# A change to a kernel

A Trainium2 kernel in raw Bass for eight cores. Each change is traced through the code before it is run; then its result is given, and at the end why.

## The inputs

From the reference program:

~~~python
kernel_name = 'mk_prb_d1_jaxref_1024_3d6b6d'
def setup_inputs(seed: int = 0):
    np.random.seed(seed)
    _w = jnp.asarray
    def _L0_attn_setup():
        import jax, jax.numpy as jnp
        import numpy as np
        D_K = 128
        key = jax.random.key(seed)
        ks = jax.random.split(key, 5)
        B, T, D = (4, 2048, 1024)
        scale = 0.02
        return {'x': jax.random.normal(ks[0], (B, T, D), dtype=jnp.float32), 'Wq': jax.random.normal(ks[1], (D, D_K), dtype=jnp.float32) * scale, 'Wk': jax.random.normal(ks[2], (D, D_K), dtype=jnp.float32) * scale, 'Wv': jax.random.normal(ks[3], (D, D_K), dtype=jnp.float32) * scale, 'Wo': jax.random.normal(ks[4], (D_K, D), dtype=jnp.float32) * scale}
    _L0_attn_in = _L0_attn_setup()
    def _L0_ffn_setup():
        import jax, jax.numpy as jnp
        import numpy as np
        B, S, D_MODEL, D_FF = (4, 2048, 1024, 4096)
        def _quantum_transform(hidden, theta, w_real, w_imag):
            imag = w_imag * jnp.sin(theta + hidden * 0.1)
            quantum_phase = jnp.cos(theta) * w_real + jnp.sin(theta) * w_imag
            return hidden + quantum_phase * imag * 0.1
        key = jax.random.key(seed)
        ks = jax.random.split(key, 8)
        return {'x': jax.random.normal(ks[0], (B, S, D_MODEL), dtype=jnp.float32), 'W1': jax.random.normal(ks[1], (D_MODEL, D_FF), dtype=jnp.float32) * (1.0 / np.sqrt(D_MODEL)), 'b1': jnp.zeros((D_FF,), dtype=jnp.float32), 'quantum_phases': jax.random.normal(ks[2], (D_FF,), dtype=jnp.float32) * (2.0 * np.pi), 'quantum_weights_real': jax.random.normal(ks[3], (D_FF,), dtype=jnp.float32) * 0.1, 'quantum_weights_imag': jax.random.normal(ks[4], (D_FF,), dtype=jnp.float32) * 0.1, 'W2': jax.random.normal(ks[5], (D_FF, D_MODEL), dtype=jnp.float32) * (1.0 / np.sqrt(D_FF)), 'b2': jnp.zeros((D_MODEL,), dtype=jnp.float32)}
    _L0_ffn_in = _L0_ffn_setup()
    _d = {
        "L0_attn_x": _L0_attn_in["x"],
        "L0_attn_Wq": _L0_attn_in["Wq"],
        "L0_attn_Wk": _L0_attn_in["Wk"],
        "L0_attn_Wv": _L0_attn_in["Wv"],
        "L0_attn_Wo": _L0_attn_in["Wo"],
        "L0_ffn_W1": _L0_ffn_in["W1"],
        "L0_ffn_b1": _L0_ffn_in["b1"],
        "L0_ffn_quantum_phases": _L0_ffn_in["quantum_phases"],
        "L0_ffn_quantum_weights_real": _L0_ffn_in["quantum_weights_real"],
        "L0_ffn_quantum_weights_imag": _L0_ffn_in["quantum_weights_imag"],
        "L0_ffn_W2": _L0_ffn_in["W2"],
        "L0_ffn_b2": _L0_ffn_in["b2"],
    }
    _x0 = _d["L0_attn_x"]
    _d["L0_attn_x"] = jax.random.normal(jax.random.fold_in(jax.random.key(seed), 1), (16, 2048, 1024), dtype=_x0.dtype)
    del _x0
    return _d
~~~

## The kernel

This version passes the check below.

~~~python
import math
import numpy as np
import ml_dtypes
from contextlib import ExitStack
import concourse.bass as bass
import concourse.mybir as mybir
from concourse.bass_utils import run_bass_kernel_spmd
F32 = mybir.dt.float32
BF16 = mybir.dt.bfloat16
AF = mybir.ActivationFunctionType
ALU = mybir.AluOpType
AX = mybir.AxisListType
NCORE = 8
T = 2048
D = 1024
DK = 128
DFF = 4096
NSEQ = 2
NTOK = NSEQ * T
NCD = D // 128
NCF = DFF // 128
GT = 256
NG = NTOK // GT
GPS = T // GT
QSCALE = float(DK) ** -0.5
LNEPS = 1e-5
LAG = 5
NRB = 12
XBAR = 3
XBAR_TILE = 5
WARM = 140
RELU_ACT = 16
HEAD = 2
NWIDE = 6
PIECES = (1,) * 20 + (2,) * 6
NPIECE = len(PIECES)
FIRST = [sum(PIECES[:p]) for p in range(NPIECE)]
PIECE_OF = [p for p in range(NPIECE) for _ in range(PIECES[p])]
MAGIC = 1.5 * 2.0 ** 23
PI_HI = 3.140625
PI_LO = math.pi - PI_HI
class Queue:
    def __init__(self, sem):
        self.sem = sem
        self.count = 0
        self.items = []
        self.passed = {}
    def after(self, *tokens):
        for tok in tokens:
            if tok is None:
                continue
            sem, value = tok
            if self.passed.get(sem.name, 0) >= value:
                continue
            self.passed[sem.name] = value
            self.items.append(lambda e, sem=sem, value=value: e.wait_ge(sem, value))
    def do(self, fn):
        self.items.append(fn)
    def mark(self, fn):
        self.count += 1
        self.items.append(lambda e: fn(e).then_inc(self.sem, 1))
        return (self.sem, self.count)
    def run(self, engine):
        for fn in self.items:
            fn(engine)
class Landing:
    def __init__(self, sem):
        self.sem = sem
        self.n = 0
    def start(self, queue, fn):
        self.n += 16
        queue.do(lambda e: fn(e).then_inc(self.sem, 16))
        return (self.sem, self.n)
def build_nc():
    nc = bass.Bass("TRN2", target_bir_lowering=False)
    def dram(name, shape, dt=F32, kind="ExternalInput"):
        return nc.dram_tensor(name, shape, dt, kind=kind).ap()
    x_in = dram("x", [NTOK, D])
    w1 = dram("w1", [D * DFF])
    w2 = dram("w2", [DFF * D])
    wqkv = dram("wqkv", [128, 3 * NCD * DK])
    wo = dram("wo", [DK, D])
    fpar = dram("fpar", [128, 4 * NCF + 8])
    b2rep = dram("b2rep", [128, D])
    maskd = dram("maskd", [128, 128], BF16)
    idn = dram("idn", [128, 128], BF16)
    out = dram("out", [NTOK, D], kind="ExternalOutput")
    with ExitStack() as ctx:
        def sbuf(name, shape, dt=F32):
            return ctx.enter_context(nc.sbuf_tensor(name, shape, dt))
        def psum(name, shape, dt=F32):
            return ctx.enter_context(nc.psum_tensor(name, shape, dt))
        def sem(name):
            return ctx.enter_context(nc.semaphore(name))
        W1_sb = sbuf("W1_sb", [128, NCD * DFF], BF16)
        W2_sb = sbuf("W2_sb", [128, NCF * D], BF16)
        Wqkv_sb = sbuf("Wqkv_sb", [128, 3 * NCD * DK], BF16)
        Wq_sb, Wk_sb, Wv_sb = (Wqkv_sb[:, i * NCD * DK:(i + 1) * NCD * DK]
                               for i in range(3))
        Wo_sb = sbuf("Wo_sb", [128, D], BF16)
        fp_sb = sbuf("fp_sb", [128, 4 * NCF + 8])
        fc_sb = fp_sb[:, 4 * NCF:4 * NCF + 8]
        Rp_sb = sbuf("Rp_sb", [128, NCF])
        ph_sb = sbuf("ph_sb", [128, NCF])
        idn_sb = sbuf("idn_sb", [128, 128], BF16)
        mask_sb = sbuf("mask_sb", [128, 128], BF16)
        X = [sbuf(f"X{i}", [128, D]) for i in range(5)]
        xn_tm = sbuf("xn_tm", [128, D], BF16)
        xn = [sbuf(f"xn{i}", [128, NCD * GT], BF16) for i in range(3)]
        Q_fm = sbuf("Q_fm", [128, GT], BF16)
        K_fm = sbuf("K_fm", [128, T], BF16)
        V_tm = sbuf("V_tm", [128, T], BF16)
        lg = sbuf("lg", [128, T])
        pr = sbuf("pr", [128, T], BF16)
        pT = sbuf("pT", [128, T], BF16)
        diag = sbuf("diag", [128, 128], BF16)
        o_fm = [sbuf(f"o_fm{i}", [128, GT], BF16) for i in range(2)]
        rb = [sbuf(f"rb{i}", [128, GT], BF16) for i in range(NRB)]
        ss = [sbuf(f"ss{i}", [128, GT], BF16) for i in range(2)]
        u2 = [sbuf(f"u2{i}", [128, GT]) for i in range(2)]
        bn = [sbuf(f"bn{i}", [128, 12]) for i in range(2)]
        mv = [sbuf(f"mv{i}", [128, 2]) for i in range(2)]
        rs = [sbuf(f"rs{i}", [128, 2]) for i in range(2)]
        mx = sbuf("mx", [128, 8])
        sm = [sbuf(f"sm{i}", [128, 2]) for i in range(2)]
        psO = [psum(f"psO{i}", [128, 512]) for i in range(4)]
        psW = [psum(f"psW{i}", [128, 512]) for i in range(2)]
        psA = [psum(f"psA{i}", [128, 512]) for i in range(2)]
        pe = Queue(sem("s_pe"))
        dve = Queue(sem("s_dve"))
        act = Queue(sem("s_act"))
        pool = Queue(sem("s_pool"))
        sp = Queue(sem("s_sp"))
        land = lambda name: Landing(sem(name))
        l_const = land("l_const")
        l_idn = land("l_idn")
        l_mask = land("l_mask")
        l_b2 = [land(f"l_b2_{i}") for i in range(5)]
        l_w1 = [land(f"l_w1_{i}") for i in range(NPIECE)]
        l_w2 = [land(f"l_w2_{i}") for i in range(NPIECE)]
        l_wqkv = land("l_wqkv")
        l_xt = land("l_xt")
        l_pt = land("l_pt")
        l_wo = land("l_wo")
        l_x = [land(f"l_x{i}") for i in range(5)]
        l_o = [[land(f"l_o{i}{h}") for h in range(2)] for i in range(5)]
        t_x = {}
        def load_x(tile, buf, *free):
            sp.after(*free)
            t_x[tile] = l_x[buf].start(sp, lambda e: e.dma_start(
                X[buf][:], x_in[tile * 128:(tile + 1) * 128, :]))
        t_const = l_const.start(sp, lambda e: e.dma_start(fp_sb[:], fpar))
        t_idn = l_idn.start(act, lambda e: e.dma_start(idn_sb[:], idn))
        for tile in range(4):
            load_x(tile, tile)
        t_mask = l_mask.start(sp, lambda e: e.dma_start(mask_sb[:], maskd))
        t_w1, t_w2 = {}, {}
        def load_w1(p):
            cols = NCD * PIECES[p] * 128
            src = w1[FIRST[p] * 128 * D:FIRST[p] * 128 * D + 128 * cols].rearrange(
                "(p c) -> p c", p=128)
            dst = W1_sb[:, FIRST[p] * D:FIRST[p] * D + cols]
            t_w1[p] = l_w1[p].start(pool, lambda e: e.dma_start(dst, src))
        def load_w2(p):
            cols = PIECES[p] * D
            src = w2[FIRST[p] * 128 * D:FIRST[p] * 128 * D + 128 * cols].rearrange(
                "(p c) -> p c", p=128)
            dst = W2_sb[:, FIRST[p] * D:FIRST[p] * D + cols]
            t_w2[p] = l_w2[p].start(pool, lambda e: e.dma_start(dst, src))
        def w1_block(c, k):
            p = PIECE_OF[c]
            at = FIRST[p] * D + (k * PIECES[p] + c - FIRST[p]) * 128
            return W1_sb[:, at:at + 128]
        t_ones = dve.mark(lambda e: e.memset(diag[:], 1.0))
        pe.after(t_ones)
        def idle_work(n):
            for _ in range(n):
                pe.do(lambda e: e.matmul(psO[3][:, 0:128], diag[:], diag[:], start=True,
                                         stop=True, skip_group_check=True))
        idle_work(WARM)
        b1c = fp_sb[:, 0:NCF]
        thc = fp_sb[:, NCF:2 * NCF]
        wrc = fp_sb[:, 2 * NCF:3 * NCF]
        wic = fp_sb[:, 3 * NCF:4 * NCF]
        tmp = [lg[:, i * NCF:(i + 1) * NCF] for i in range(6)]
        act.do(lambda e: e.preload_act_table_set("trig_and_small"))
        def angles():
            dve.after(t_const)
            k0 = dve.mark(lambda e: e.tensor_scalar(
                tmp[0], thc, 1.0 / math.pi, MAGIC, ALU.mult, ALU.add))
            dve.after(k0)
            k1 = dve.mark(lambda e: e.tensor_scalar(
                tmp[0], tmp[0], MAGIC, None, ALU.subtract))
            dve.after(k1)
            k2 = dve.mark(lambda e: e.scalar_tensor_tensor(
                tmp[1], tmp[0], -PI_HI, thc, ALU.mult, ALU.add))
            dve.after(k2)
            k3 = dve.mark(lambda e: e.scalar_tensor_tensor(
                tmp[1], tmp[0], -PI_LO, tmp[1], ALU.mult, ALU.add))
            act.after(k3)
            act.do(lambda e: e.activation(tmp[2], tmp[1], AF.Sin))
            t_sc = act.mark(lambda e: e.activation(
                tmp[3], tmp[1], AF.Sin, bias=fc_sb[:, 0:1]))
            return t_sc
        def phases(t_sc):
            dve.after(t_sc)
            k4 = dve.mark(lambda e: e.tensor_tensor(tmp[4], tmp[3], wrc, ALU.mult))
            k5 = dve.mark(lambda e: e.tensor_tensor(tmp[5], tmp[2], wic, ALU.mult))
            dve.after(k5)
            k6 = dve.mark(lambda e: e.tensor_tensor(tmp[4], tmp[4], tmp[5], ALU.add))
            dve.after(k6)
            t_rp = dve.mark(lambda e: e.scalar_tensor_tensor(
                Rp_sb[:], tmp[4], 0.1, wic, ALU.mult, ALU.mult))
            t_ph = dve.mark(lambda e: e.scalar_tensor_tensor(
                ph_sb[:], b1c, 0.1, tmp[1], ALU.mult, ALU.add))
            return t_rp, t_ph
        bank_no = [0]
        bank_free = [None, None]
        def take_bank():
            b = bank_no[0] % 2
            bank_no[0] += 1
            return b, bank_free[b]
        t_xn = {}
        xn_buf = [g % 3 for g in range(NG)]
        t_tm_free = {}
        f1_done = {}
        ln_ix = [0]
        def ln_stats(tile, buf):
            i = ln_ix[0] % 2
            ln_ix[0] += 1
            dve.after(t_x[tile])
            dve.do(lambda e: e.bn_stats(bn[i][:, 0:6], X[buf][:, 0:512]))
            t = dve.mark(lambda e: e.bn_stats(bn[i][:, 6:12], X[buf][:, 512:1024]))
            dve.after(t)
            t = dve.mark(lambda e: e.bn_aggr(mv[i][:], bn[i][:]))
            pool.after(t)
            t = pool.mark(lambda e: e.tensor_scalar(
                rs[i][:, 0:1], mv[i][:, 1:2], LNEPS, None, ALU.add))
            pool.after(t, t_const)
            t = pool.mark(lambda e: e.tensor_tensor(
                rs[i][:, 1:2], rs[i][:, 0:1], fc_sb[:, 1:2], ALU.pow))
            return i, t
        def ln_norm(buf, st, tm, tm_key):
            i, t = st
            dve.after(t, t_tm_free.get(tm_key))
            return dve.mark(lambda e: e.tensor_scalar(
                tm, X[buf][:], mv[i][:, 0:1], rs[i][:, 1:2],
                ALU.subtract, ALU.mult))
        def ln_transpose(tile, tm, tm_key, t_norm, copier):
            g, tt = divmod(tile, 2)
            b, free = take_bank()
            ps = psA[b][:].bitcast(BF16)
            pe.after(t_norm, t_idn, free)
            for k in range(NCD):
                fn = lambda e, k=k: e.transpose(
                    ps[:, k * 128:(k + 1) * 128], tm[:, k * 128:(k + 1) * 128],
                    idn_sb[:])
                if k < NCD - 1:
                    pe.do(fn)
            t = pe.mark(fn)
            t_tm_free[tm_key] = t
            copier.after(t, f1_done[g - 3] if g >= 3 else None)
            dst = xn[xn_buf[g]][:].rearrange("p (k n) -> p k n", k=NCD)[
                :, :, tt * 128:(tt + 1) * 128]
            src = ps.rearrange("p (k n) -> p k n", k=NCD)
            t_xn[g, tt] = bank_free[b] = copier.mark(
                (lambda e: e.copy(dst, src)) if copier is act else
                (lambda e: e.tensor_copy(dst, src)))
        def ln_move(tile, t_norm):
            g, tt = divmod(tile, 2)
            dst = xn[xn_buf[g]][:].rearrange("p (k n) -> p k n", k=NCD)[
                :, :, tt * 128:(tt + 1) * 128]
            sp.after(t_norm, f1_done[g - 3] if g >= 3 else None)
            t_xn[g, tt] = t_tm_free["tm"] = l_xt.start(
                sp, lambda e: e.dma_start_transpose(dst, xn_tm[:]))
        t_q, t_k, t_v = {}, {}, {}
        def qk(g):
            b, free = take_bank()
            xg = xn[xn_buf[g]]
            pe.after(t_xn[g, 0], t_xn[g, 1], t_wqkv, free)
            for col, w in ((0, Wq_sb), (GT, Wk_sb)):
                for k in range(NCD):
                    fn = lambda e, k=k, col=col, w=w: e.matmul(
                        psA[b][:, col:col + GT], w[:, k * DK:(k + 1) * DK],
                        xg[:, k * GT:(k + 1) * GT], start=(k == 0),
                        stop=(k == NCD - 1), skip_group_check=True)
                    if col == 0 or k < NCD - 1:
                        pe.do(fn)
            t = pe.mark(fn)
            pos = (g % GPS) * GT
            act.after(t)
            t_q[g] = act.mark(lambda e: e.activation(
                Q_fm[:], psA[b][:, 0:GT], AF.Copy, scale=QSCALE))
            t_k[g] = bank_free[b] = act.mark(lambda e: e.copy(
                K_fm[:, pos:pos + GT], psA[b][:, GT:2 * GT]))
        def vv(g):
            b, free = take_bank()
            xg = xn[xn_buf[g]]
            pe.after(t_wqkv, free)
            for tt in range(2):
                for k in range(NCD):
                    fn = lambda e, k=k, tt=tt: e.matmul(
                        psA[b][:, tt * 128:(tt + 1) * 128],
                        xg[:, k * GT + tt * 128:k * GT + (tt + 1) * 128],
                        Wv_sb[:, k * DK:(k + 1) * DK], start=(k == 0),
                        stop=(k == NCD - 1), skip_group_check=True)
                    if tt == 0 or k < NCD - 1:
                        pe.do(fn)
            t = pe.mark(fn)
            pos = (g % GPS) * GT
            act.after(t)
            t_v[g] = bank_free[b] = act.mark(lambda e: e.copy(
                V_tm[:, pos:pos + GT], psA[b][:, 0:GT]))
        state = {"exp": None, "pt": None, "pv": None}
        t_max, t_exp, t_diag, t_pt, t_o = {}, {}, {}, {}, {}
        wo_done = {}
        seg_w = lambda J, si: min((J % 16 + 1) * 128 - si * 512, 512)
        n_seg = lambda J: (J % 16) // 4 + 1
        def logits(J, si):
            g, half = divmod(J, 2)
            w = seg_w(J, si)
            last = si == n_seg(J) - 1
            b, free = take_bank()
            pe.after(t_q[g], t_k[g], free)
            t = pe.mark(lambda e: e.matmul(
                psA[b][:, 0:w], Q_fm[:, half * 128:(half + 1) * 128],
                K_fm[:, si * 512:si * 512 + w], start=True, stop=True,
                skip_group_check=True))
            dve.after(t, state["exp"])
            seen = w - 128 if last else w
            if seen:
                t = dve.mark(lambda e: e.tensor_scalar(
                    lg[:, si * 512:si * 512 + seen], psA[b][:, 0:seen], 1.0, None,
                    ALU.mult, ALU.max, accum_out=mx[:, si:si + 1]))
            if last:
                own = lg[:, si * 512 + seen:si * 512 + w]
                top = si + 1 if seen else si
                dve.after(t_mask)
                t = dve.mark(lambda e: e.tensor_tensor(
                    own, psA[b][:, seen:w], mask_sb[:], ALU.add))
                dve.after(t)
                t = dve.mark(lambda e: e.tensor_reduce(
                    mx[:, top:top + 1], own, AX.X, ALU.max))
                dve.after(t)
                t_max[J] = dve.mark(lambda e: e.tensor_reduce(
                    mx[:, 5:6], mx[:, 0:top + 1], AX.X, ALU.max, negate=True))
            bank_free[b] = t
        def expo(J):
            n = (J % 16 + 1) * 128
            act.do(lambda e: e.preload_act_table_set("exp_and_others"))
            act.after(t_max[J], state["pt"])
            state["exp"] = t_exp[J] = act.mark(lambda e: e.activation(
                pr[:, 0:n], lg[:, 0:n], AF.Exp, bias=mx[:, 5:6],
                accum_out=sm[J % 2][:, 0:1]))
            act.do(lambda e: e.preload_act_table_set("trig_and_small"))
            dve.after(t_exp[J])
            t = dve.mark(lambda e: e.reciprocal(sm[J % 2][:, 1:2], sm[J % 2][:, 0:1]))
            if J >= XBAR_TILE:
                dve.after(t)
                state["exp"] = t_diag[J] = dve.mark(lambda e: e.tensor_scalar(
                    pr[:, 0:n], pr[:, 0:n], sm[J % 2][:, 1:2], None, ALU.mult))
                return
            dve.after(t, state["pt"])
            t_diag[J] = dve.mark(lambda e: e.tensor_scalar(
                diag[:], idn_sb[:], sm[J % 2][:, 1:2], None, ALU.mult))
        def probs_move(J):
            n = (J % 16 + 1) * 128
            dst = pT[:, 0:n].rearrange("p (c q) -> p c q", q=128)
            sp.after(t_diag[J], state["pv"])
            state["pt"] = t_pt[J, n_seg(J) - 1] = l_pt.start(
                sp, lambda e: e.dma_start_transpose(dst, pr[:, 0:n]))
        def probs_t(J, si):
            w = seg_w(J, si)
            b, free = take_bank()
            pe.after(t_diag[J], free)
            for c in range(w // 128):
                fn = lambda e, c=c: e.matmul(
                    psA[b][:, c * 128:(c + 1) * 128],
                    pr[:, si * 512 + c * 128:si * 512 + (c + 1) * 128],
                    diag[:], start=True, stop=True, skip_group_check=True)
                if c < w // 128 - 1:
                    pe.do(fn)
            state["pt"] = t = pe.mark(fn)
            act.after(t)
            t_pt[J, si] = bank_free[b] = act.mark(lambda e: e.copy(
                pT[:, si * 512:si * 512 + w], psA[b][:, 0:w]))
        def weighted(J):
            g, half = divmod(J, 2)
            qi = J % 16
            b, free = take_bank()
            pe.after(t_pt[J, n_seg(J) - 1], t_v[g], free)
            for c in range(qi + 1):
                fn = lambda e, c=c: e.matmul(
                    psA[b][:, 0:128], V_tm[:, c * 128:(c + 1) * 128],
                    pT[:, c * 128:(c + 1) * 128], start=(c == 0),
                    stop=(c == qi), skip_group_check=True)
                if c < qi:
                    pe.do(fn)
            state["pv"] = t = pe.mark(fn)
            act.after(t, wo_done[g - 2] if g >= 2 else None)
            t_o[J] = bank_free[b] = act.mark(lambda e: e.copy(
                o_fm[g % 2][:, half * 128:(half + 1) * 128], psA[b][:, 0:128]))
        passes = [(g, a, b) for a, b in ((0, 6), (6, 12), (12, 18), (18, 25), (25, 32))
                  for g in range(2)]
        passes += [(g, 0, NCF) for g in range(2, NG)]
        units = [(0, c) for c in range(HEAD)]
        for c in range(NCF):
            units.append((1, c))
            if c + HEAD < NCF:
                units.append((0, c + HEAD))
        units += [(g, c) for g in range(2, NG) for c in range(NCF)]
        NU = len(units)
        unit_of = {units[u]: u for u in range(NU)}
        turns = [(unit_of[g, c], c == a, c == b - 1, b == NCF)
                 for g, a, b in passes for c in range(a, b)]
        wide = psW + psO
        wide_ss = [ss[0][:], ss[1][:]] + [
            lg[:, 1536 + 128 * i:1664 + 128 * i].bitcast(BF16) for i in range(NWIDE - 2)]
        rb_free = [(i, None) for i in range(NRB)]
        rb_of, rb_ix = {}, {}
        t_sin, t_stt, t_relu = {}, {}, {}
        bank_out = [None] * 4
        res = {}
        t_res = {}
        def f1(u):
            g, c = units[u]
            xg = xn[xn_buf[g]]
            bank = wide[u] if u < NWIDE else psW[u % 2]
            sines = wide_ss[u] if u < NWIDE else ss[u % 2][:]
            old = u - NWIDE if u < NWIDE + 2 else u - 2
            pe.after(t_w1[PIECE_OF[c]], t_xn[g, 0], t_xn[g, 1], t_stt.get(old))
            for k in range(NCD):
                fn = lambda e, k=k: e.matmul(
                    bank[:, 0:GT], w1_block(c, k), xg[:, k * GT:(k + 1) * GT],
                    start=(k == 0), stop=(k == NCD - 1), skip_group_check=True)
                if k < NCD - 1:
                    pe.do(fn)
            t = pe.mark(fn)
            f1_done[g] = t
            act.after(t, t_ph, t_stt.get(old))
            t_sin[u] = act.mark(lambda e: e.activation(
                sines, bank[:, 0:GT], AF.Sin, scale=0.1, bias=ph_sb[:, c:c + 1]))
            if u >= 1:
                relu(u - 1)
            dve.after(t_sin[u], t_rp, t_relu[u - 2] if 2 <= u < RELU_ACT + 2 else None)
            t_stt[u] = dve.mark(lambda e: e.scalar_tensor_tensor(
                u2[u % 2][:], sines, Rp_sb[:, c:c + 1],
                bank[:, 0:GT], ALU.mult, ALU.add))
        def on_act(u):
            return 4 <= u < RELU_ACT and u % 2 == 0
        def relu(u):
            c = units[u][1]
            i, free = rb_free.pop(0)
            rb_of[u] = rb[i]
            if on_act(u):
                act.after(t_stt[u], free)
                t_relu[u] = act.mark(lambda e: e.activation(
                    rb_of[u][:], u2[u % 2][:], AF.Relu, bias=b1c[:, c:c + 1]))
            else:
                dve.after(t_stt[u], free)
                t_relu[u] = dve.mark(lambda e: e.tensor_scalar(
                    rb_of[u][:], u2[u % 2][:], b1c[:, c:c + 1], 0.0,
                    ALU.add, ALU.max))
            rb_ix[u] = i
        def evict(g, i, done, final):
            tt, h = divmod(i, 2)
            xt = X[res[g][tt]]
            dve.after(done, t_res[g][tt] if final else None)
            partial[g, i] = bank_out[i] = dve.mark(lambda e: e.tensor_tensor(
                xt[:, h * 512:(h + 1) * 512], psO[i][:],
                xt[:, h * 512:(h + 1) * 512], ALU.add))
            return bank_out[i]
        def store(g, i, t):
            tt, h = divmod(i, 2)
            buf = res[g][tt]
            tile = 2 * g + tt
            sp.after(t)
            return l_o[buf][h].start(sp, lambda e: e.dma_start(
                out[tile * 128:(tile + 1) * 128, h * 512:(h + 1) * 512],
                X[buf][:, h * 512:(h + 1) * 512]))
        x_free = []
        partial = {}
        def wo_share(g):
            pe.after(t_wo, t_o[2 * g], t_o[2 * g + 1])
            for i in range(4):
                tt, h = divmod(i, 2)
                fn = lambda e, i=i, tt=tt, h=h: e.matmul(
                    psO[i][:], o_fm[g % 2][:, tt * 128:(tt + 1) * 128],
                    Wo_sb[:, h * 512:(h + 1) * 512], start=False,
                    stop=False, skip_group_check=True)
                if i < 3:
                    pe.do(fn)
            wo_done[g] = pe.mark(fn)
        def f2(ns):
            us = [turns[n][0] for n in ns]
            g = units[us[0]][0]
            first, last, final = turns[ns[0]][1], turns[ns[-1]][2], turns[ns[-1]][3]
            for u in us:
                pe.after(t_relu[u], t_w2[PIECE_OF[units[u][1]]])
            for i in range(4):
                tt, h = divmod(i, 2)
                if first:
                    pe.after(bank_out[i] if ns[0] else t_stt.get(2 + i))
                for u in us:
                    c = units[u][1]
                    fn = lambda e, i=i, tt=tt, h=h, u=u, c=c: e.matmul(
                        psO[i][:], rb_of[u][:, tt * 128:(tt + 1) * 128],
                        W2_sb[:, c * D + h * 512:c * D + (h + 1) * 512],
                        start=first and u == us[0], stop=last and u == us[-1],
                        skip_group_check=True)
                    if u == us[-1] and (last or i == 3):
                        done = pe.mark(fn)
                    else:
                        pe.do(fn)
                if last:
                    t = evict(g, i, done, final)
                    if final:
                        t = store(g, i, t)
                        if h == 1:
                            buf = res[g][tt]
                            x_free.append((buf, (
                                (l_o[buf][0].sem, l_o[buf][0].n), t)))
            for u in us:
                rb_free.append((rb_ix[u], done))
            for fn in after_turn.pop(ns[-1], []):
                fn()
        plan = {}
        after_turn = {}
        def at(slot, fn):
            plan.setdefault(slot, []).append(fn)
        ln_state = {}
        def take_x(tile):
            buf, free = x_free.pop(0)
            load_x(tile, buf, *free)
            return buf
        def plan_ln(g):
            base = 32 * (g - 2)
            a, b = 2 * g, 2 * g + 1
            def load(tile):
                ln_state[tile] = 4 if tile == 4 else take_x(tile)
            def stats(tile):
                ln_state[tile] = (ln_state[tile], ln_stats(tile, ln_state[tile]))
            def norm(tile):
                buf, st = ln_state[tile]
                t = ln_norm(buf, st, xn_tm[:], "tm")
                ln_state[tile] = t
                x_free.append((buf, (t,)))
            def trans(tile):
                if tile >= 2 * XBAR:
                    ln_move(tile, ln_state[tile])
                else:
                    ln_transpose(tile, xn_tm[:], "tm", ln_state[tile], dve)
            if a == 4:
                ln_state[a] = 4
            else:
                at(base + 6, lambda: load(a))
            sa, na, lb, ta, sb, nb, tb = {
                2: (21, 22, 23, 25, 30, 31, 33), 3: (12, 13, 15, 30, 20, 33, 34),
            }.get(g, (10, 15, 15, 18, 22, 26, 27))
            at(base + sa, lambda: stats(a))
            at(base + na, lambda: norm(a))
            at(base + lb, lambda: load(b))
            at(base + ta, lambda: trans(a))
            at(base + sb, lambda: stats(b))
            at(base + nb, lambda: norm(b))
            at(base + tb, lambda: trans(b))
        def usual_lag(slot):
            return 9 if slot < 62 else LAG
        lag = {}
        def plan_tile(J, l0, e0, t0, p0):
            for si in range(n_seg(J)):
                at(l0 + si, lambda si=si: logits(J, si))
                if J < XBAR_TILE:
                    at(t0 + 2 * (si // 2), lambda si=si: probs_t(J, si))
            at(e0, lambda: expo(J))
            if J >= XBAR_TILE:
                at(e0 + 1, lambda: probs_move(J))
            at(p0, lambda: weighted(J))
            for slot, less in ((2, 2), (3, 2), (4, 1), (5, 1)):
                lag[e0 + slot] = usual_lag(e0 + slot) - less
        def plan_att(g):
            base = 32 * (g - 1)
            a, b = 2 * g, 2 * g + 1
            q0 = base + (7 if g == 3 else 3)
            at(q0, lambda: qk(g))
            at(q0 + 1, lambda: vv(g))
            for si in range(n_seg(a)):
                at(q0 + 2 + si, lambda si=si: logits(a, si))
                at(base + (16, 18, 20, 21)[si], lambda si=si: logits(b, si))
            at(base + 10, lambda: expo(a))
            at(base + 22, lambda: expo(b))
            at(base + 11, lambda: probs_move(a))
            at(base + 26, lambda: weighted(a))
            at(base + 28, lambda: probs_move(b))
            at(base + 33, lambda: weighted(b))
            few = 2 if a % 16 >= 4 else 3
            for s, e, left in ((12, 14, few), (14, 17, 3), (17, 19, 4),
                               (24, 26, few), (26, 29, 3), (29, 33, 4)):
                for slot in range(base + s, base + e):
                    lag[slot] = left
        def plan_res(g):
            base = 32 * g
            def load(tt):
                res.setdefault(g, []).append(take_x(2 * g + tt))
            for tt in range(2):
                at(base + 16 + 2 * tt, lambda tt=tt: load(tt))
                at(base + 19 + 2 * tt, lambda tt=tt: add_b2(g, tt, t_x[2 * g + tt]))
            at(base + 14, lambda: wo_share(g))
        def add_b2(g, tt, *ready):
            buf = res[g][tt]
            pool.after(*ready)
            t = l_b2[buf].start(pool, lambda e: e.dma_start(
                X[buf][:], b2rep, accum_op=ALU.add))
            t_res.setdefault(g, []).append(t)
        tms = [(xn_tm[:], "tm"), (pr[:, 0:D], "p0"), (pr[:, D:2 * D], "p1"),
               (lg[:, 1024:1536].bitcast(BF16), "lg")]
        sts, norms = {}, {}
        def norm(tile):
            norms[tile] = ln_norm(tile, sts[tile], *tms[tile])
        def stats(tile):
            sts[tile] = ln_stats(tile, tile)
        t_sc = angles()
        pool.after(t_sc)
        for p in range(4):
            load_w1(p)
        stats(0)
        load_w1(4)
        t_rp, t_ph = phases(t_sc)
        stats(1)
        load_w1(5)
        load_w1(6)
        norm(0)
        norm(1)
        ln_transpose(0, *tms[0], norms[0], act)
        idle_work(8)
        ln_transpose(1, *tms[1], norms[1], act)
        idle_work(10)
        stats(2)
        stats(3)
        norm(2)
        norm(3)
        def load_all(*pieces):
            for which, p in pieces:
                (load_w1 if which == 1 else load_w2)(p)
        load_all((2, 0), (2, 1), (2, 2), (2, 3), (2, 4), (2, 5), (1, 7), (1, 8), (1, 9),
                 (1, 10))
        t_wqkv = l_wqkv.start(pool, lambda e: e.dma_start(Wqkv_sb[:], wqkv))
        load_all((1, 11), (2, 6), (2, 7), (1, 12), (2, 8), (2, 9), (2, 10), (2, 11),
                 (1, 13), (1, 14))
        t_wo = l_wo.start(pool, lambda e: e.dma_start(Wo_sb[:], wo))
        load_all((1, 15), (1, 16), (1, 17), (2, 12), (2, 13), (1, 18), (2, 14), (2, 15),
                 (2, 16), (2, 17), (1, 19), (1, 20), (1, 21), (2, 18), (2, 19), (1, 22),
                 (2, 20), (2, 21), (2, 22), (1, 23), (1, 24), (1, 25), (2, 23), (2, 24),
                 (2, 25))
        at(0, lambda: idle_work(8))
        for tile in (2, 3):
            at(1, lambda tile=tile: ln_transpose(tile, *tms[tile], norms[tile], act))
            at(1, lambda: idle_work(16))
        at(16, lambda: load_x(4, 4, t_stt[14]))
        def first_attention():
            state["exp"] = t_rp
            dve.after(t_tm_free["lg"], t_ph)
            state["pt"] = t_tm_free["p1"]
            act.after(t_tm_free["p0"])
        res[0], res[1] = [0, 1], [2, 3]
        turn_of = {p: sum(b - a for _, a, b in passes[:p]) for p in range(11)}
        for g, p in ((0, 6), (1, 7)):
            after_turn[turn_of[p] + 2] = [lambda g=g: wo_share(g)]
            after_turn[turn_of[p + 1] - 1] = [lambda g=g: [
                add_b2(g, tt, partial[g, 2 * tt], partial[g, 2 * tt + 1])
                for tt in range(2)]]
        for g, slot in ((0, 20), (1, 28), (2, 37)):
            at(slot, lambda g=g: qk(g))
            at(slot + 1, lambda g=g: vv(g))
        at(22, first_attention)
        plan_tile(0, 22, 23, 27, 29)
        plan_tile(1, 24, 27, 31, 32)
        plan_tile(2, 33, 34, 38, 39)
        plan_tile(3, 35, 38, 42, 43)
        plan_tile(4, 40, 43, 47, 50)
        plan_tile(5, 48, 54, 58, 62)
        for slot in range(64):
            lag.setdefault(slot, usual_lag(slot))
        for g in range(2, NG):
            plan_ln(g)
        for g in range(2, NG):
            if g >= 3:
                plan_att(g)
            plan_res(g)
        pass_end = [n for n in range(NU) if turns[n][2]]
        end_of = [min(e for e in pass_end if e >= n) for n in range(NU)]
        nxt = 0
        for slot in range(NU + 4):
            if slot < NU:
                f1(slot)
            elif slot == NU:
                relu(NU - 1)
            for fn in plan.pop(slot, []):
                fn()
            while nxt < NU and slot - nxt >= lag.get(slot, LAG):
                end = end_of[nxt]
                ns = [nxt] if nxt < end - 2 else list(range(nxt, end + 1))
                if len(ns) > 1 and slot < end + min(3, lag.get(slot, LAG)):
                    break
                assert all(turns[n][0] < slot for n in ns)
                f2(ns)
                nxt = ns[-1] + 1
        assert nxt == NU and not plan and not after_turn
        for buf in range(5):
            for h in range(2):
                if l_o[buf][h].n:
                    sp.after((l_o[buf][h].sem, l_o[buf][h].n))
        with nc.Block() as block:
            @block.sync
            def _(e):
                sp.run(e)
            @block.gpsimd
            def _(e):
                pool.run(e)
            @block.vector
            def _(e):
                dve.run(e)
            @block.scalar
            def _(e):
                act.run(e)
            @block.tensor
            def _(e):
                pe.run(e)
    return nc
def kernel(L0_attn_x, L0_attn_Wq, L0_attn_Wk, L0_attn_Wv, L0_attn_Wo,
           L0_ffn_W1, L0_ffn_b1, L0_ffn_quantum_phases,
           L0_ffn_quantum_weights_real, L0_ffn_quantum_weights_imag,
           L0_ffn_W2, L0_ffn_b2):
    f32 = lambda a: np.ascontiguousarray(np.asarray(a, dtype=np.float32))
    x = f32(L0_attn_x)
    wq, wk, wv, wo = f32(L0_attn_Wq), f32(L0_attn_Wk), f32(L0_attn_Wv), f32(L0_attn_Wo)
    w1, w2 = f32(L0_ffn_W1), f32(L0_ffn_W2)
    b2 = f32(L0_ffn_b2)
    def by_piece(w, axes):
        return np.concatenate([np.ascontiguousarray(
            w(slice(128 * FIRST[p], 128 * (FIRST[p] + PIECES[p]))).transpose(axes)
        ).reshape(-1) for p in range(NPIECE)])
    w1r = by_piece(lambda f: w1[:, f].reshape(NCD, 128, -1), (1, 0, 2))
    w2r = by_piece(lambda f: w2[f].reshape(-1, 128, D), (1, 0, 2))
    rows = lambda w: w.reshape(NCD, 128, DK).transpose(1, 0, 2).reshape(128, NCD * DK)
    wqkv = np.ascontiguousarray(np.concatenate([rows(wq), rows(wk), rows(wv)], axis=1))
    per_feat = lambda a: f32(a).reshape(NCF, 128).T
    fpar = np.ascontiguousarray(np.concatenate(
        [per_feat(L0_ffn_b1), per_feat(L0_ffn_quantum_phases),
         per_feat(L0_ffn_quantum_weights_real),
         per_feat(L0_ffn_quantum_weights_imag)], axis=1))
    b2rep = np.ascontiguousarray(np.broadcast_to(b2.reshape(1, D), (128, D)))
    maskd = np.where(np.triu(np.ones((128, 128), dtype=bool), k=1),
                     np.float32(-1e9), np.float32(0.0)).astype(ml_dtypes.bfloat16)
    idn = np.eye(128, dtype=ml_dtypes.bfloat16)
    fcst = np.zeros((128, 8), dtype=np.float32)
    fcst[:, 0] = math.pi / 2
    fcst[:, 1] = -0.5
    fpar = np.ascontiguousarray(np.concatenate([fpar, fcst], axis=1))
    nc = build_nc()
    in_maps = []
    for i in range(NCORE):
        xc = np.ascontiguousarray(x[NSEQ * i:NSEQ * (i + 1)].reshape(NTOK, D))
        in_maps.append({
            "x": xc, "w1": w1r, "w2": w2r, "wqkv": wqkv, "wo": wo,
            "fpar": fpar, "b2rep": b2rep, "maskd": maskd, "idn": idn,
        })
    res = run_bass_kernel_spmd(nc, in_maps, core_ids=list(range(NCORE)))
    outs = [r["out"].reshape(NSEQ, T, D) for r in res.results]
    return np.ascontiguousarray(np.concatenate(outs, axis=0))
~~~

## The check

Each version is built for the chip and then run in the instruction-level simulator with its race detector on. The run must end, and the outputs must be finite and agree with the reference within bounds. A version can fail by a data race, a semaphore race, a deadlock, NaN or inf, wrong values, a read of memory that it has not written, or a refusal by the build. The simulator fills memory that was never written with NaN and refuses most reads of bytes that still belong to an earlier tile. The race detector takes semaphore waits and drains, with what follows from them, as order. Queue order serves between TensorE's matmuls and transposes, except in the row-tile case below; on another engine it does not order a compute instruction's write after an earlier compute instruction's read, whatever the distance. It also counts as data races, when nothing orders them, two engines on one PSUM bank and 32-partition quadrant, reads included; two matmuls from different row tiles of one tiling mode into one bank and quadrant; and two Pool instructions in which different Q7 cores both read or both write the same 16 partitions, the cores being counted from each operand's start partition. A wait on an engine's compute instruction covers its earlier compute instructions. Most reads of SBUF or PSUM bytes last written under another tensor's name are refused, padding included.

## Change 1, to the kernel above

~~~diff
--- before.py
+++ after.py
@@ -26,10 +26,10 @@
 LNEPS = 1e-5
 LAG = 5
 NRB = 12
-XBAR = 3
+XBAR = 4
 XBAR_TILE = 5
 WARM = 140
-RELU_ACT = 16
+RELU_ACT = 64
 HEAD = 2
 NWIDE = 6
 PIECES = (1,) * 20 + (2,) * 6
@@ -233,8 +233,8 @@
             t = dve.mark(lambda e: e.bn_stats(bn[i][:, 6:12], X[buf][:, 512:1024]))
             dve.after(t)
             t = dve.mark(lambda e: e.bn_aggr(mv[i][:], bn[i][:]))
-            pool.after(t)
-            t = pool.mark(lambda e: e.tensor_scalar(
+            dve.after(t)
+            t = dve.mark(lambda e: e.tensor_scalar(
                 rs[i][:, 0:1], mv[i][:, 1:2], LNEPS, None, ALU.add))
             pool.after(t, t_const)
             t = pool.mark(lambda e: e.tensor_tensor(
@@ -400,7 +400,7 @@
             act.after(t, wo_done[g - 2] if g >= 2 else None)
             t_o[J] = bank_free[b] = act.mark(lambda e: e.copy(
                 o_fm[g % 2][:, half * 128:(half + 1) * 128], psA[b][:, 0:128]))
-        passes = [(g, a, b) for a, b in ((0, 6), (6, 12), (12, 18), (18, 25), (25, 32))
+        passes = [(g, a, b) for a, b in ((0, 6), (6, 14), (14, 23), (23, 32))
                   for g in range(2)]
         passes += [(g, 0, NCF) for g in range(2, NG)]
         units = [(0, c) for c in range(HEAD)]
@@ -416,7 +416,9 @@
         wide = psW + psO
         wide_ss = [ss[0][:], ss[1][:]] + [
             lg[:, 1536 + 128 * i:1664 + 128 * i].bitcast(BF16) for i in range(NWIDE - 2)]
-        rb_free = [(i, None) for i in range(NRB)]
+        rb_all = [r[:] for r in rb] + [pT[:, T // 2 + i * GT:T // 2 + (i + 1) * GT]
+                                       for i in range(4)]
+        rb_free = [(i, None) for i in range(len(rb_all))]
         rb_of, rb_ix = {}, {}
         t_sin, t_stt, t_relu = {}, {}, {}
         bank_out = [None] * 4
@@ -450,16 +452,18 @@
             return 4 <= u < RELU_ACT and u % 2 == 0
         def relu(u):
             c = units[u][1]
+            if u >= 64:
+                rb_free[:] = [f for f in rb_free if f[0] < NRB]
             i, free = rb_free.pop(0)
-            rb_of[u] = rb[i]
+            rb_of[u] = rb_all[i]
             if on_act(u):
                 act.after(t_stt[u], free)
                 t_relu[u] = act.mark(lambda e: e.activation(
-                    rb_of[u][:], u2[u % 2][:], AF.Relu, bias=b1c[:, c:c + 1]))
+                    rb_of[u], u2[u % 2][:], AF.Relu, bias=b1c[:, c:c + 1]))
             else:
                 dve.after(t_stt[u], free)
                 t_relu[u] = dve.mark(lambda e: e.tensor_scalar(
-                    rb_of[u][:], u2[u % 2][:], b1c[:, c:c + 1], 0.0,
+                    rb_of[u], u2[u % 2][:], b1c[:, c:c + 1], 0.0,
                     ALU.add, ALU.max))
             rb_ix[u] = i
         def evict(g, i, done, final):
@@ -555,7 +559,7 @@
             else:
                 at(base + 6, lambda: load(a))
             sa, na, lb, ta, sb, nb, tb = {
-                2: (21, 22, 23, 25, 30, 31, 33), 3: (12, 13, 15, 30, 20, 33, 34),
+                2: (21, 22, 23, 25, 30, 31, 33), 3: (12, 13, 15, 30, 20, 31, 33),
             }.get(g, (10, 15, 15, 18, 22, 26, 27))
             at(base + sa, lambda: stats(a))
             at(base + na, lambda: norm(a))
@@ -565,7 +569,7 @@
             at(base + nb, lambda: norm(b))
             at(base + tb, lambda: trans(b))
         def usual_lag(slot):
-            return 9 if slot < 62 else LAG
+            return 11 if slot < 62 else LAG
         lag = {}
         def plan_tile(J, l0, e0, t0, p0):
             for si in range(n_seg(J)):
@@ -581,11 +585,10 @@
         def plan_att(g):
             base = 32 * (g - 1)
             a, b = 2 * g, 2 * g + 1
-            q0 = base + (7 if g == 3 else 3)
-            at(q0, lambda: qk(g))
-            at(q0 + 1, lambda: vv(g))
+            at(base + 3, lambda: qk(g))
+            at(base + 4, lambda: vv(g))
             for si in range(n_seg(a)):
-                at(q0 + 2 + si, lambda si=si: logits(a, si))
+                at(base + 5 + si, lambda si=si: logits(a, si))
                 at(base + (16, 18, 20, 21)[si], lambda si=si: logits(b, si))
             at(base + 10, lambda: expo(a))
             at(base + 22, lambda: expo(b))
@@ -623,9 +626,9 @@
         pool.after(t_sc)
         for p in range(4):
             load_w1(p)
+        t_rp, t_ph = phases(t_sc)
         stats(0)
         load_w1(4)
-        t_rp, t_ph = phases(t_sc)
         stats(1)
         load_w1(5)
         load_w1(6)
@@ -642,20 +645,20 @@
         def load_all(*pieces):
             for which, p in pieces:
                 (load_w1 if which == 1 else load_w2)(p)
-        load_all((2, 0), (2, 1), (2, 2), (2, 3), (2, 4), (2, 5), (1, 7), (1, 8), (1, 9),
+        load_all((2, 0), (2, 1), (1, 7), (2, 2), (2, 3), (2, 4), (2, 5), (1, 8), (1, 9),
                  (1, 10))
         t_wqkv = l_wqkv.start(pool, lambda e: e.dma_start(Wqkv_sb[:], wqkv))
-        load_all((1, 11), (2, 6), (2, 7), (1, 12), (2, 8), (2, 9), (2, 10), (2, 11),
-                 (1, 13), (1, 14))
+        load_all((1, 11), (1, 12), (2, 6), (2, 7), (1, 13), (2, 8), (2, 9), (1, 14))
         t_wo = l_wo.start(pool, lambda e: e.dma_start(Wo_sb[:], wo))
-        load_all((1, 15), (1, 16), (1, 17), (2, 12), (2, 13), (1, 18), (2, 14), (2, 15),
-                 (2, 16), (2, 17), (1, 19), (1, 20), (1, 21), (2, 18), (2, 19), (1, 22),
-                 (2, 20), (2, 21), (2, 22), (1, 23), (1, 24), (1, 25), (2, 23), (2, 24),
-                 (2, 25))
+        load_all((2, 10), (2, 11), (2, 12), (2, 13), (1, 15), (1, 16), (1, 17), (1, 18),
+                 (1, 19), (1, 20), (2, 14), (2, 15), (2, 16), (2, 17), (1, 21), (2, 18),
+                 (2, 19), (2, 20), (2, 21), (1, 22), (1, 23), (1, 24), (2, 22), (1, 25),
+                 (2, 23), (2, 24), (2, 25))
         at(0, lambda: idle_work(8))
-        for tile in (2, 3):
-            at(1, lambda tile=tile: ln_transpose(tile, *tms[tile], norms[tile], act))
-            at(1, lambda: idle_work(16))
+        at(1, lambda: ln_transpose(2, *tms[2], norms[2], act))
+        at(1, lambda: idle_work(16))
+        at(1, lambda: ln_transpose(3, *tms[3], norms[3], dve))
+        at(1, lambda: idle_work(10))
         at(16, lambda: load_x(4, 4, t_stt[14]))
         def first_attention():
             state["exp"] = t_rp
@@ -663,8 +666,8 @@
             state["pt"] = t_tm_free["p1"]
             act.after(t_tm_free["p0"])
         res[0], res[1] = [0, 1], [2, 3]
-        turn_of = {p: sum(b - a for _, a, b in passes[:p]) for p in range(11)}
-        for g, p in ((0, 6), (1, 7)):
+        turn_of = {p: sum(b - a for _, a, b in passes[:p]) for p in range(9)}
+        for g, p in ((0, 4), (1, 5)):
             after_turn[turn_of[p] + 2] = [lambda g=g: wo_share(g)]
             after_turn[turn_of[p + 1] - 1] = [lambda g=g: [
                 add_b2(g, tt, partial[g, 2 * tt], partial[g, 2 * tt + 1])
@@ -684,7 +687,7 @@
         for g in range(2, NG):
             plan_ln(g)
         for g in range(2, NG):
-            if g >= 3:
+            if g >= XBAR - 1:
                 plan_att(g)
             plan_res(g)
         pass_end = [n for n in range(NU) if turns[n][2]]
~~~

### Trace

1. Hunks in order.
- `XBAR = 4`, `RELU_ACT = 64`: tiles 6 and 7 go through `psA`; even relus 4..62 run on `act`.
- `ln_stats`: the write of `rs[i][:, 0:1]` moves to `dve`.
- `passes`: four ranges per group.
- `rb_all`: four buffers in `pT[:, 1024:2048]`.
- `relu`: filters `rb_free` from unit 64.
- `plan_ln`, group 3: `nb` 31, `tb` 33.
- `usual_lag` 11.
- `plan_att`: `qk(3)` at slot 67.
- `phases` before `stats(0)`.
- `load_all` reordered; tile 3 is copied by `dve`.
- `turn_of`, `after_turn` keys.
- `g >= XBAR - 1`, which is `g >= 3`.

2. Turns. `unit_of[0, c]` is c for c < 2, else 2c−1. `unit_of[1, c]` is 2c+2 up to c = 29, then 62 and 63. Passes start at turns 0, 6, 12, 20, 28, 37, 46, 55 and end at 63. Lag is 9 at slots 25, 26, 29, 30, 36, 37, 40, 41, 45, 46, 56, 57; 10 at 27, 28, 31, 32, 38, 39, 42, 43, 47, 48, 58, 59; 5 from 62; else 11.

3. Does `assert all(turns[n][0] < slot ...)` hold? Slot: turns issued.
- 11: 0; 12: 1; 13: 2; 14: 3-5 (unit 9); 17: 6; 18: 7; 19: 8; 20: 9-11 (unit 12).
- 23: 12; 24: 13; 25: 14-16; 26: 17-19 (unit 25 < 26).
- 29: 20; 30: 21; 32: 22; 34: 23; 35: 24; 36: 25-27 (unit 28).
- 37: 28; 39: 29; 40: 30, 31; 41: 32; 43: 33; 45: 34-36 (unit 43).
- 46: 37; 48: 38; 50: 39; 51: 40; 52: 41; 53: 42; 54: 43-45 (unit 46).
- 56: 46, 47; 57: 48; 59: 49; 61: 50; 62: 51, 52-54 (unit 61 < 62), 55-57.
- 63: 58; 64: 59; 65: 60; 66: 61-63 (66 ≥ 63+3).

The tightest cases have a margin of one slot. `relu(25)` is emitted inside `f1(26)`, ahead of the `while`, so `t_relu[25]` exists. The same holds for unit 61.

4. Can `rb_free.pop(0)` meet an empty list? After `f1(s)` the buffers held number s minus the turns issued: 14−3, 25−14, 45−34 and 62−51 all give 11, the maximum, against 16. At slot 65 turns 60-63 hold four buffers, so 12 are free and at least 8 survive the filter. Indices 12..15 returned later are dropped at the next `relu`.

5. Do the new buffers collide with the probabilities in `pT`? `probs_t` and `probs_move` write `pT[:, 0:n]` with n = (J%16+1)·128: 768 for J = 5, 896 for J = 6, 1024 for J = 7. All stop at or below column 1024. J = 8 writes 1152 columns, at slot 96+11 = 107, behind `sp.after(t_diag[J], state["pv"])`. `state["pv"]` is then the mark of `weighted(7)` at slot 64+33 = 97. The last matmul that can read such a buffer is at slot 66, earlier on `pe`, and a wait on a later instruction covers it. That matmul itself waited on `t_relu[u]`, so the relu writes are covered too. `weighted(8)` reads only columns its own transpose wrote. The slices are [128, 256] bf16 under the name `pT`, written by relu before `f2` reads them. First use has `free = None`, and nothing touched those columns before.

6. Relu on `act`. It waits `act.after(t_stt[u], free)`. The overwrite of `u2[u % 2]` waits on `t_relu[u - 2]` for u < 66, which includes unit 62's reader at u = 64. From u = 66, `relu(u-1)` waits on `t_stt[u-1]`, a `dve` mark later than `relu(u-2)`, before `stt(u)` issues. The Trainium skill, "ScalarE: Activation LUTs", lists relu among the cheap functions present in every table set, so the `trig_and_small` preload serves it.

7. Epsilon add on `dve`. `dve.after(t)` orders it after `bn_aggr`, and `pool.after(t, t_const)` now waits on that `dve` mark. Is the write of `rs[i][:, 0:1]` ordered after the previous `pow` that read it? `ln_norm` does `dve.after(t, ...)` on that `pow`, and each norm precedes the stats two tiles on: norms 0, 1 before stats 2, 3; norm(6) at 45 before stats(8) at 74; norm(7) at 63 before stats(9) at 86. The `pow` write of `rs[i][:, 1:2]` follows a `dve` mark later than the old norm's read. The removed pool wait on `bn_aggr` is implied by the new one.

8. Tiles 6 and 7. trans(6) is at 32+30 = 62, and `f1_done[0]` is then unit 61, the last reader of `xn[0]`, so `copier.after(t, f1_done[g - 3])` guards the copy. norm(7) at 63 waits on `t_tm_free["tm"]`, the transposes of slot 62. trans(7) is at 65, so `t_xn[3, 1]` exists for `qk(3)` at 67. Slot 62 emits `weighted(5)`, then trans(6), each taking its bank's `free` token. `logits(6)` at 69 and 70 precede `expo(6)` at 74 and wait on `state["exp"]`. norm(8) at 79 waits on tile 7's transposes.

9. `X` rotation. Buffer 4 serves tiles 4-7. `x_free` receives 0 and 1 at slot 62, 4 at 63, then 2 and 3 at 66. Load(8) at 70 takes 0 with both store tokens, load(9) at 79 takes 1, and the residuals at 80 and 82 take 4 and 2. Each reload waits on the token stored with its buffer.

10. `after_turn`. Keys are 30 and 36 for group 0, 39 and 45 for group 1, and each is an `ns[-1]` in step 3, so the dict empties. `wo_share(0)` at slot 40 finds `t_o[0]`, `t_o[1]` (slots 29, 32). `wo_share(1)` at 50 finds `t_o[2]`, `t_o[3]` (39, 43). Both use `start=False` after the pass's first matmul, so they accumulate once. `weighted(4)` at 50 finds `wo_done[0]`. `add_b2` waits on the third pass's `partial`; the final evicts at 62 and 66 wait on `t_res`.

11. Prologue. The w1 loads name 0-6, then 7..25 once each; w2 names 0..25 once each. `phases` waits on `t_sc`, which depends only on `angles`. Tile 3 takes bank 1 behind tile 1's copy, and `dve` reads it after the `pe` mark while `act` reads bank 0. The two copies write disjoint column blocks of `xn[1]`, and `f1(2)` waits on both tokens. The bf16 source starts at the bank's base, so it is element-aligned.

12. Hang? Every `after` takes a token from an instruction already emitted, and each queue runs in emission order, so the waits form no cycle. No tensor or semaphore is added.

13. Weighing. The build-time assertions hold with a one-slot margin, and every moved access has a wait that orders it. The riskiest new access is the J = 8 transpose over `pT[:, 1024:1152]`, closed by `sp.after(t_diag[J], state["pv"])`. The arithmetic changes only in how partial sums are grouped. The forecast is a pass.

Verdict before the run: it passes the check (chance of passing: 90 in 100).

### Result

The version passed the check. It also gave the right result on a Trainium2 chip.

## Why change 1 passed

A near version failed with a data race:

~~~text
PsumBankConflict: PSUM bank conflict (core 0): DVE READ(psA1) and the earlier Activation READ(psA1) both use PSUM bank 7, partitions 0-31, and nothing orders them: the earlier instruction is Activation instruction #5 and engine DVE is only synchronized with Activation instructions through #3.
Prior Instruction I-3709 : ACT TensorCopy out=[dt.bfloat16@xn0_set+128:[[2048, 128], [256, 4], [1, 128]]] in=[dt.bfloat16@psA1_set:[[1024, 128], [1, 512]]]  update:S[s_act]++1
Current Instruction I-650 : DVE TensorCopy out=[dt.bfloat16@xn0_set+1152:[[2048, 128], [256, 4], [1, 128]]] in=[dt.bfloat16@psA1_set+512:[[1024, 128], [1, 512]]]  update:S[s_dve]++1
~~~

From that version to this one (the hunks that bear on the fault; 3 others are left out):

~~~diff
--- before.py
+++ after.py
@@ -260,16 +260,11 @@
             t = pe.mark(fn)
             t_tm_free[tm_key] = t
+            copier.after(t, f1_done[g - 3] if g >= 3 else None)
             dst = xn[xn_buf[g]][:].rearrange("p (k n) -> p k n", k=NCD)[
                 :, :, tt * 128:(tt + 1) * 128]
             src = ps.rearrange("p (k n) -> p k n", k=NCD)
-            share = NCD // len(copiers)
-            t_xn[g, tt] = []
-            for q, copier in enumerate(copiers):
-                copier.after(t, f1_done[g - 3] if g >= 3 else None)
-                to, of = (a[:, q * share:(q + 1) * share] for a in (dst, src))
-                t_xn[g, tt].append(copier.mark(
-                    (lambda e, to=to, of=of: e.copy(to, of)) if copier is act else
-                    (lambda e, to=to, of=of: e.tensor_copy(to, of))))
-            bank_free[b] = t_xn[g, tt][-1]
+            t_xn[g, tt] = bank_free[b] = copier.mark(
+                (lambda e: e.copy(dst, src)) if copier is act else
+                (lambda e: e.tensor_copy(dst, src)))
         def ln_move(tile, t_norm):
             g, tt = divmod(tile, 2)
@@ -643,5 +637,5 @@
         ln_transpose(0, *tms[0], norms[0], act)
         idle_work(8)
-        ln_transpose(1, *tms[1], norms[1], act, dve)
+        ln_transpose(1, *tms[1], norms[1], act)
         idle_work(10)
         stats(2)
@@ -664,5 +658,5 @@
         at(1, lambda: ln_transpose(2, *tms[2], norms[2], act))
         at(1, lambda: idle_work(16))
-        at(1, lambda: ln_transpose(3, *tms[3], norms[3], act, dve))
+        at(1, lambda: ln_transpose(3, *tms[3], norms[3], dve))
         at(1, lambda: idle_work(10))
         at(16, lambda: load_x(4, 4, t_stt[14]))
~~~

The exposed place is the copy out of `psA` in `ln_transpose`, where the change adds `dve` as copier for tile 3 beside `act` for tile 2. The deciding rule stands in the message and in the Trainium skill, "PSUM — Partial Sum Buffer", which agree: two engines on one bank and quadrant collide, read against read and on disjoint columns included.

The passing code gives each transpose's bank one copier. `take_bank()` alternates, so tile 2 gets bank 0 and tile 3 bank 1. `t_xn[g, tt] = bank_free[b] = copier.mark(...)` makes that copy the token that the bank's next `pe.after(t_norm, t_idn, free)` waits on, and the next copier waits on that `pe` mark.

The near version called `ln_transpose(1, *tms[1], norms[1], act, dve)` and split the bank with `share = NCD // len(copiers)`. Each copier waited only on the `pe` mark `t`, never on the other. The message shows tile 1: I-3709 reads `psA1_set` into `xn0_set+128`, and I-650 reads `psA1_set+512` into `xn0_set+1152`, which is 128 + 4·256. Tile 3's split call has the same form; no message shows it.

Another new access, the relu buffers in `pT[:, 1024:2048]`, is closed by `sp.after(t_diag[J], state["pv"])`, which at slot 107 waits on `weighted(7)` of slot 97.

The trace in hindsight. The forecast was right. Step 11 decided the risk that the near version exposes: `dve` reads bank 1 while `act` reads bank 0. It never stated the bank rule, and step 13 ranked the `pT` overwrite above it. Steps 3, 4, 5, 9 and 10 recount correctly.

Step 2 is false in "5 from 62": that holds through slot 75; `plan_att` sets the lag to 2, 3 or 4 in ranges from slot 76 (64+12). The turns after slot 66 were not run by hand; the pass settles that `assert nxt == NU` and the turn assertion hold there. No step rested on left-out lines.

When a PSUM evacuation is moved to, or shared with, a second engine, check that the two engines read different banks or quadrants or that one waits on the other's mark, directly or through another engine's mark as through `pe` here; disjoint columns of one bank are not enough.
